# A change to a kernel

A Trainium2 kernel in raw Bass. Each change is traced through the code before it is run; then its result is given, and at the end why.

## The inputs

From the reference program:

~~~python
kernel_name = 'mk_cond_resid_d2_seqx_r4_e79b26'
~~~

The reference program's inputs, by name, type and shape:

~~~text
x: float32 [2, 1024, 256]
cond_1024: float32 [2, 256]
L0_cond_W_in: float32 [256, 256]
L0_cond_b_in: float32 [256]
L0_cond_Wih0: float32 [768, 256]
L0_cond_Whh0: float32 [768, 256]
L0_cond_bih0: float32 [768]
L0_cond_bhh0: float32 [768]
L0_cond_Wih1: float32 [768, 256]
L0_cond_Whh1: float32 [768, 256]
L0_cond_bih1: float32 [768]
L0_cond_bhh1: float32 [768]
L0_cond_W_out: float32 [256, 256]
L0_cond_b_out: float32 [256]
L0_cond_W_gate: float32 [256, 256]
L0_cond_b_gate: float32 [256]
L1_cond_router_W: float32 [512, 8]
L1_cond_router_bias: float32 [8]
L1_cond_w1: float32 [256, 512]
L1_cond_w3: float32 [256, 512]
L1_cond_w2: float32 [512, 256]
L1_cond_W1e: float32 [8, 256, 256]
L1_cond_W2e: float32 [8, 256, 256]
~~~

## The kernel

This version passes the check below.

~~~python
from contextlib import ExitStack
import concourse.bass as bass
from concourse import mybir
from concourse.alu_op_type import AluOpType as ALU
ACT = mybir.ActivationFunctionType
AX = mybir.AxisListType
F32 = mybir.dt.float32
P = 128
B, T, D = 2, 1024, 256
KT = D // P
NQ = 4
U = D // NQ
UB = U // 32
NGATE = 4
CH = 16
ROWS = CH * B
BODY = 4 * CH
LAG = CH + 3
ELT = 6
HELD = 3
PITCH = ROWS * UB * ELT
OWN = B * UB * ELT
DIAG = PITCH + OWN
HS, E, HE = 512, 8, 256
TB = 512
TG = BODY * B
MLAG = BODY + LAG + 4
SH = HS // P
UNITS = [("s", i) for i in range(SH)] + [("e", i) for i in range(E)]
TSTEP = 2 * BODY
HALF = TSTEP // 2
TURN_STEP = ("r", "n", "z")
ACT_STEP = ("r", "z", "n")
STATE_STEP = ("pre_n", "keep", "h")
def turn_at(j, gate):
    return len(TURN_STEP) * j + TURN_STEP.index(gate) + 1
def act_at(j, gate):
    return len(ACT_STEP) * j + ACT_STEP.index(gate) + 1
def state_at(j, what):
    return len(STATE_STEP) * j + STATE_STEP.index(what) + 1
def bias_placed(j):
    assert BIAS_STEPS[-1] + 1 < j
    return state_at(BIAS_STEPS[-1] + 1, "h")
BIAS_STEPS = range(1, 1 + NGATE)
def projection_pieces():
    return {8: (0, 0), 10: (0, 1), 1: (1, 0), 2: (1, 1)}
class Mixture:
    def __init__(self):
        self.ops = {k: [] for k in ("pe", "act", "dve", "pool")}
        self.when, self.value, self.engine = {}, {}, {}
    def add(self, engine, name, waits, issue, beside=False):
        pieces = projection_pieces()
        busy = lambda h: engine == "pe" and h % 2 == 0 and (h // 2 + MLAG) % CH in pieces
        last = self.ops[engine][-1][0] if self.ops[engine] else -1
        gap = lambda w: 2 if engine == "pe" and self.engine[w] in ("act", "pool") else 1
        h = max([self.when[w] + gap(w) for w in waits] + [last + (0 if beside else 1)])
        while busy(h):
            h += 1
        assert h < TSTEP, (name, h)
        done_before = [n for n, e in self.engine.items() if e == engine and self.when[n] // HALF == h // HALF]
        self.when[name], self.engine[name], self.value[name] = h, engine, len(done_before) + 1
        self.ops[engine].append((h, name, waits, issue))
    def half(self, name):
        return self.when[name] // HALF
    def total(self, engine, half):
        return sum(1 for n, e in self.engine.items() if e == engine and self.half(n) == half)
    def past_half(self, engine, half):
        mine = [o for o in self.ops[engine] if o[0] // HALF == half]
        late = [k for k, o in enumerate(mine) if any(self.half(w) != half for w in o[2])]
        if late or half == 0:
            k = max(late, default=0)
            return half, k + 1, mine[k][0]
        before = [o for o in self.ops[engine] if o[0] // HALF == half - 1]
        return half - 1, len(before), before[-1][0]
    def past_slot(self, half):
        return max(max(self.past_half(k, half)[2] for k in self.ops), half * HALF) // 2
def gru_moe_kernel(nc, a, out):
    with ExitStack() as ctx:
        def sb(name, *shape):
            return ctx.enter_context(nc.sbuf_tensor(name, list(shape), F32))
        def sem(name):
            return ctx.enter_context(nc.semaphore(name))
        w_in = sb("w_in", P, KT, D)
        w_x = [sb(f"w_x{l}", P, KT, NQ, 3 * U) for l in range(2)]
        w_h = [sb(f"w_h{l}", P, KT, NQ, 3 * U) for l in range(2)]
        biases = [sb(f"biases{l}", P, NGATE * U) for l in range(2)]
        w_out = sb("w_out", P, KT, D)
        w_gate = sb("w_gate", P, KT, D)
        w_r = sb("w_r", P, 2 * KT, E)
        w_1 = sb("w_1", P, KT, HS)
        w_3 = sb("w_3", P, KT, HS)
        w_2 = sb("w_2", P, SH, D)
        w_1e = sb("w_1e", P, E, KT, HE)
        w_2e = sb("w_2e", P, E, KT, D)
        b_in = sb("b_in", P, KT)
        b_out = sb("b_out", P, KT)
        b_gate = sb("b_gate", P, KT)
        b_r = sb("b_r", E, 1)
        cond = sb("cond", P, KT, B)
        ones = sb("ones", P, ROWS)
        x_t = sb("x_t", P, KT, T * B)
        mixed = sb("mixed", P, KT, T * B + ROWS)
        hist = sb("hist", P, KT, ROWS + T * B)
        w_b = [hist[:, 0, l * NQ * NGATE * U:(l + 1) * NQ * NGATE * U].rearrange("p (q u) -> p q u", q=NQ) for l in range(2)]
        in_bias = sb("in_bias", P, KT, B)
        gate_th = sb("gate_th", P, KT, B)
        gate1 = sb("gate1", P, KT, B)
        b_gate_half = sb("b_gate_half", P, KT)
        r_bias = sb("r_bias", E, B)
        stage = [sb(f"stage{l}", P, KT, ROWS) for l in range(2)]
        slots = [sb(f"slots{l}", P, CH * DIAG) for l in range(2)]
        r_pre = [sb(f"r_pre{l}", P, ROWS, UB) for l in range(2)]
        z_pre = [sb(f"z_pre{l}", P, ROWS, UB) for l in range(2)]
        n_first = [sb(f"n_first{l}", P, ROWS, UB, 3) for l in range(2)]
        n_second = [[sb(f"n_second{l}_{p}", P, ROWS, UB, 3) for p in range(2)] for l in range(2)]
        n_scan = [sb(f"n_scan{l}", P, B * UB, 3) for l in range(2)]
        z_th = [sb(f"z_th{l}", P, B * UB) for l in range(2)]
        gated = sb("gated", P, KT, TG)
        x2 = sb("x2", P, KT, TG)
        y = sb("y", P, KT, TG)
        NB = TG // 32
        score_th = sb("score_th", E, TG)
        scores = sb("scores", 32, 2, TG)
        by_tok = sb("by_tok", 32, 2, NB, 32)
        gt = sb("gt", 32, NB, E, E)
        ge = sb("ge", 32, NB, E, E)
        lower = sb("lower", 32, E, E)
        rank = sb("rank", 32, NB, E)
        mask = sb("mask", 32, NB, E)
        sel = sb("sel", 32, NB, E)
        denom = sb("denom", 32, NB)
        big = sb("big", 32, NB)
        recip = sb("recip", 32, NB)
        tie = sb("tie", 32, NB)
        comb = sb("comb", 32, NB, 32)
        comb_t = sb("comb_t", P, TG)
        pick = sb("pick", P, E, P)
        c_all = sb("c_all", P, E, TG)
        act_t = [sb(f"act_t{i}", P, KT, TG) for i in range(2)]
        mid = sb("mid", P, 2, TG)
        hid = [sb(f"hid{i}", P, KT, TG) for i in range(2)]
        banks = [ctx.enter_context(nc.psum_tensor(f"bank{i}", [P, 512], F32)) for i in range(8)]
        gates = [[banks[2 * l + p] for p in range(2)] for l in range(2)]
        acc = banks[4][:, 0:KT * TG].rearrange("p (m n) -> p m n", m=KT)
        ups = [banks[5 + i][:, 0:2 * TG].rearrange("p (m n) -> p m n", m=2) for i in range(2)]
        misc = banks[7][:, :].rearrange("p (m n) -> p m n", n=TG)
        s_ld = sem("s_ld")
        s_xld = [sem(f"s_xld{i}") for i in range(B * T // TB)]
        s_bld = sem("s_bld")
        s_wld = [sem(f"s_wld{l}") for l in range(2)]
        s_mld = sem("s_mld")
        s_set = sem("s_set")
        s_bias = sem("s_bias")
        s_pick = sem("s_pick")
        s_mps = sem("s_mps")
        s_cps = sem("s_cps")
        s_mix = sem("s_mix")
        s_gate = sem("s_gate")
        s_stg = sem("s_stg")
        s_bps = sem("s_bps")
        s_bsb = sem("s_bsb")
        s_x0 = sem("s_x0")
        s_hist = sem("s_hist")
        KINDS = ("pe", "turn", "act", "state", "pool", "x", "xn", "go")
        sets = [[{k: sem(f"s_{k}{l}_{p}") for k in KINDS} for p in range(2)] for l in range(2)]
        m_sets = [{k: sem(f"m_{k}_{p}") for k in ("pe", "dve", "act", "pool", "out", "go")} for p in range(2)]
        def numbers(semaphores):
            nums = [s.num for s in semaphores.values()]
            assert nums == list(range(nums[0], nums[0] + len(nums)))
            return range(nums[0], nums[0] + len(nums))
        first_loads = [(w_in, "w_in"), (b_in, "b_in"), (cond, "cond"), (w_gate, "w_gate"), (b_gate, "b_gate"), (w_r, "w_r")]
        gru_loads = [[(w_x[l], f"w_x{l}"), (w_h[l], f"w_h{l}")] for l in range(2)]
        late_loads = [(w_out, "w_out"), (w_1, "w_1"), (w_3, "w_3"), (w_2, "w_2"), (w_1e, "w_1e"), (w_2e, "w_2e"),
                      (b_out, "b_out"), (b_r, "b_r")]
        NTB = B * T // TB
        def load_x(sp, nb):
            sp.dma_start(x_t[:, :, nb * TB:(nb + 1) * TB], a["x_t"][:, :, nb * TB:(nb + 1) * TB]).then_inc(s_xld[nb], 16)
        def own_rows(j):
            return slice(B * j, B * j + B)
        def slot_cells(l, j, shift=0):
            return slots[l][:, j * DIAG + shift:j * DIAG + shift + OWN]
        def slot_part(l, j, e):
            return slots[l][:, j * DIAG + e:j * DIAG + OWN:ELT]
        def slot_tile(l, j, kt):
            at = j * PITCH + kt * ELT + HELD
            step = UB * ELT
            return slots[l][:, at:at + (B * (j + 1) - 1) * step + 1:step]
        def schedule(s0, n):
            for s in range(s0, s0 + n):
                yield s, (s if s < T else None), (s - LAG if 0 <= s - LAG < T else None)
        def mixing_at(s):
            i, kt = divmod(s - 1, KT)
            return (KT + i, kt) if s >= 1 and KT + i < NTB * KT else None
        def by_columns(pe, ps, w, x, start, stop):
            for g in range(NQ):
                strip = slice(32 * g, 32 * g + 32)
                mm = pe.matmul(ps[strip], w[:, strip], x, start=start, stop=stop, tile_position=(0, 32 * g),
                               skip_group_check=True)
            return mm
        def feature_tile(w, m):
            return w[:, m * P:(m + 1) * P]
        def mix_input(pe, i, kt):
            nb, m = divmod(i, KT)
            if kt == 0:
                if m == 0:
                    pe.wait_ge(s_xld[nb], 16)
                if i >= 4:
                    pe.wait_ge(s_mix, B * (i - 3))
            mm = by_columns(pe, banks[4 + i % 4][:], feature_tile(w_in[:, kt], m), x_t[:, kt, nb * TB:(nb + 1) * TB],
                            kt == 0, kt == KT - 1)
            if kt == KT - 1:
                mm.then_inc(s_mps, 1)
        def place_biases(pe, l):
            for p in range(2):
                for g in range(NQ):
                    mm = pe.matmul(gates[l][p][32 * g:32 * g + 32, 0:NGATE * U], ones[:, :], w_b[l][:, g, :], start=True, stop=False,
                                   tile_position=(0, 32 * g), skip_group_check=True)
            mm.then_inc(s_bps, 1)
        def project(pe, l, p, kt, last=None):
            for g in range(NQ):
                mm = pe.matmul(gates[l][p][32 * g:32 * g + 32, U:NGATE * U], stage[l][:, kt, :], w_x[l][:, kt, g, :],
                               start=False, stop=False, tile_position=(0, 32 * g), skip_group_check=True)
            if last is not None:
                mm.then_inc(last, 1)
        def recur(pe, l, t):
            p, j = t // CH % 2, t % CH
            s = sets[l][p]
            if j:
                pe.wait_ge(s["state"], state_at(j - 1, "h"))
            elif t >= CH:
                pe.wait_ge(sets[l][1 - p]["state"], state_at(CH - 1, "h"))
            if j == 0:
                pe.wait_ge(sets[l][1 - p]["xn"], 1)
            if j == CH - 1 and t < T - 1:
                pe.wait_ge(s["go"], 1)
            for kt in range(KT):
                for g in range(NQ):
                    mm = pe.matmul(gates[l][p][32 * g:32 * g + B * (j + 1), 0:3 * U], slot_tile(l, j, kt), w_h[l][:, kt, g, :],
                                   start=False, stop=False, tile_position=(0, 32 * g), skip_group_check=True)
            mm.then_inc(s["pe"], 1)
        def pe_slots(pe, s0, n, base):
            for s, t0, t1 in schedule(s0, n):
                c, j = divmod(s, CH)
                p = c % 2
                if t0 is not None:
                    recur(pe, 0, t0)
                if mixing_at(s):
                    mix_input(pe, *mixing_at(s))
                l, kt = projection_pieces().get(j, (None, None))
                if l == 1 and CH <= s < T + CH:
                    if kt == 0:
                        pe.wait_ge(sets[0][p]["pool"], 1)
                        if c == 1:
                            pe.wait_ge(s_wld[1], 16 * len(gru_loads[1]))
                        if c > 2:
                            pe.wait_ge(sets[1][p]["state"], bias_placed(j + CH - LAG % CH))
                    project(pe, 1, 1 - p, kt, sets[1][p]["x"] if kt == KT - 1 else None)
                if l == 0 and t0 is not None:
                    if kt == 0:
                        pe.wait_ge(sets[0][p]["pool"], 2)
                        if c:
                            pe.wait_ge(sets[0][p]["state"], bias_placed(j))
                    project(pe, 0, 1 - p, kt, sets[0][p]["x"] if kt == KT - 1 else None)
                mixture_at(pe, "pe", s, 0, base)
                if t1 is not None:
                    recur(pe, 1, t1)
                mixture_at(pe, "pe", s, 1, base)
        def blocks(ap):
            return ap.rearrange("p (b i) -> p b i", i=32)
        def turn_xn(v, l, p):
            v.transpose(n_second[l][p][:, :, :, 2].rearrange("p i b -> p b i"),
                        blocks(gates[l][p][:, 3 * U:4 * U])).then_inc(sets[l][1 - p]["xn"], 1)
        def dve_turn(v, l, t):
            p, j = t // CH % 2, t % CH
            s = sets[l][p]
            v.wait_ge(s["pe"], j + 1)
            if j == 0:
                v.wait_ge(sets[l][1 - p]["xn"], 1)
            if j == CH - 1 and t < T - 1:
                v.wait_ge(s["go"], 1)
            v.transpose(r_pre[l][:].rearrange("p i b -> p b i"), blocks(gates[l][p][:, 2 * U:3 * U])).then_inc(s["turn"], 1)
            v.transpose(n_first[l][:, :, :, 2].rearrange("p i b -> p b i"), blocks(gates[l][p][:, 0:U])).then_inc(s["turn"], 1)
            v.transpose(z_pre[l][:].rearrange("p i b -> p b i"), blocks(gates[l][p][:, U:2 * U])).then_inc(s["turn"], 1)
        def dve_n(v, l, t):
            p, j = t // CH % 2, t % CH
            s = sets[l][p]
            own = own_rows(j)
            v.wait_ge(s["act"], act_at(j, "r"))
            v.wait_ge(s["turn"], turn_at(j, "n"))
            v.tensor_tensor_scan(n_scan[l][:].rearrange("p c e -> p (c e)"), n_first[l][:, own].rearrange("p i b e -> p (i b e)"),
                                 n_second[l][p][:, own].rearrange("p i b e -> p (i b e)"), 0.0, ALU.mult, ALU.add)\
                .then_inc(s["state"], 1)
        def dve_keep(v, l, t):
            p, j = t // CH % 2, t % CH
            s = sets[l][p]
            v.wait_ge(s["act"], act_at(j, "z"))
            v.tensor_scalar(slot_part(l, j, HELD + 1), z_th[l][:], -0.5, 0.5, ALU.mult, ALU.add).then_inc(s["state"], 1)
        def dve_h(v, l, t):
            p, j = t // CH % 2, t % CH
            s = sets[l][p]
            v.wait_ge(s["act"], act_at(j, "n"))
            v.wait_ge(s["state"], state_at(j, "keep"))
            if j == 0:
                v.wait_ge(s["pool"], 1)
            v.tensor_tensor_scan(slot_cells(l, (j + 1) % CH), slot_cells(l, j, 1), slot_cells(l, j), 0.0, ALU.mult, ALU.add)\
                .then_inc(s["state"], 1)
        def dve_slots(v, s0, n, base):
            for s, t0, t1 in schedule(s0, n):
                c, j = divmod(s, CH)
                p = c % 2
                if 0 <= s - 1 - LAG < T:
                    dve_h(v, 1, s - 1 - LAG)
                if t0 is not None:
                    dve_turn(v, 0, t0)
                    dve_n(v, 0, t0)
                    if j == 12:
                        v.wait_ge(sets[0][p]["x"], 1)
                        turn_xn(v, 0, 1 - p)
                    dve_keep(v, 0, t0)
                mixture_at(v, "dve", s, 0, base)
                if CH <= s < T + CH and j == 2:
                    v.wait_ge(sets[1][p]["x"], 1)
                    turn_xn(v, 1, 1 - p)
                if t0 is not None:
                    dve_h(v, 0, t0)
                if t1 is not None:
                    dve_turn(v, 1, t1)
                    dve_n(v, 1, t1)
                    dve_keep(v, 1, t1)
                mixture_at(v, "dve", s, 1, base)
        def act_step(act, l, t):
            p, j = t // CH % 2, t % CH
            s = sets[l][p]
            own = own_rows(j)
            act.wait_ge(s["turn"], turn_at(j, "r"))
            if j == CH - 1 and t < T - 1:
                act.wait_ge(s["go"], 1)
            act.activation(n_second[l][p][:, own, :, 0], r_pre[l][:, own], ACT.Tanh, scale=0.5).then_inc(s["act"], 1)
            act.wait_ge(s["turn"], turn_at(j, "z"))
            act.activation(z_th[l][:].rearrange("p (i b) -> p i b", b=UB), z_pre[l][:, own], ACT.Tanh, scale=0.5).then_inc(s["act"], 1)
            act.wait_ge(s["state"], state_at(j, "pre_n"))
            act.activation(slot_part(l, j, HELD - 1), n_scan[l][:, :, 2], ACT.Tanh).then_inc(s["act"], 1)
            if CH <= t < T - CH and j in BIAS_STEPS:
                quarter = slice((j - BIAS_STEPS[0]) * U, (j - BIAS_STEPS[0] + 1) * U)
                act.activation(gates[l][1 - p][:, quarter], biases[l][:, quarter], ACT.Identity)
        def mixed_tanh(act, i):
            nb, m = divmod(i, KT)
            act.wait_ge(s_mps, i + 1)
            for b in range(B):
                act.activation(mixed[:, m, nb * TB + b:(nb + 1) * TB:B], banks[4 + i % 4][:, b::B], ACT.Tanh,
                               bias=in_bias[:, m, b:b + 1]).then_inc(s_mix, 1)
        def act_slots(act, s0, n, base):
            for s, t0, t1 in schedule(s0, n):
                if t0 is not None:
                    act_step(act, 0, t0)
                if mixing_at(s - 1) and mixing_at(s - 1)[1] == KT - 1:
                    mixed_tanh(act, mixing_at(s - 1)[0])
                mixture_at(act, "act", s, 0, base)
                if t1 is not None:
                    act_step(act, 1, t1)
                mixture_at(act, "act", s, 1, base)
        def read_out(pool, l, dst, done):
            by = slots[l][:].rearrange("p (j r) -> p j r", r=DIAG)
            view = dst.rearrange("p k (j b) -> p k j b", b=B)
            for kt in range(KT):
                own = by[:, :, 0:OWN].rearrange("p j (b k e) -> p j b k e", b=B, e=ELT)[:, :, :, kt, HELD]
                pool.tensor_copy(view[:, kt, 0:CH - 1], own[:, 1:CH])
                last = pool.tensor_copy(view[:, kt, CH - 1], own[:, 0])
            last.then_inc(done, 1)
        def pool_slots(pool, s0, n, base):
            for s, t0, t1 in schedule(s0, n):
                c, j = divmod(s, CH)
                p = c % 2
                if s == CH:
                    pool.wait_ge(s_mix, B * NTB * KT)
                if j == 0 and s <= T:
                    if s >= CH:
                        pool.wait_ge(sets[0][1 - p]["go"], 1)
                        pool.wait_ge(sets[0][1 - p]["state"], state_at(CH - 1, "h"))
                    read_out(pool, 0, stage[1][:], sets[0][p]["pool"])
                    if t0 is not None:
                        pool.tensor_copy(stage[0][:], mixed[:, :, bass.ds(base + (c + 1) * ROWS, ROWS)])\
                            .then_inc(sets[0][p]["pool"], 1)
                if t1 is not None and t1 % CH == 0:
                    cb = t1 // CH
                    pb = cb % 2
                    if t1 >= CH:
                        pool.wait_ge(sets[1][1 - pb]["go"], 1)
                        pool.wait_ge(sets[1][1 - pb]["state"], state_at(CH - 1, "h"))
                    read_out(pool, 1, hist[:, :, bass.ds(base + cb * ROWS, ROWS)], sets[1][pb]["pool"])
                if s == T + LAG:
                    pool.wait_ge(sets[1][1]["state"], state_at(CH - 1, "h"))
                    read_out(pool, 1, hist[:, :, T * B:], s_hist)
                mixture_at(pool, "pool", s, 0, base)
                mixture_at(pool, "pool", s, 1, base)
        def sp_slots(sp, s0, n, base):
            for s, t0, t1 in schedule(s0, n):
                for l, t in ((0, t0), (1, t1)):
                    if t is not None and t % CH == 0:
                        p = t // CH % 2
                        now = sets[l][p]
                        sp.wait_ge(now["pe"], 1)
                        sp.wait_ge(now["turn"], turn_at(0, "r"))
                        sp.wait_ge(now["act"], act_at(0, "r"))
                        sp.wait_ge(now["pool"], 2 - l)
                        sp.sem_clear(numbers(sets[l][1 - p]))
                        sp.sem_inc(now["go"], 1)
                m = s - MLAG
                if not 0 <= m < T:
                    continue
                for half in range(2):
                    if m % BODY != mix.past_slot(half):
                        continue
                    for k in mix.ops:
                        in_set, count, _ = mix.past_half(k, half)
                        sp.wait_ge(m_sets[in_set][k], count)
                    sp.sem_clear(numbers(m_sets[1 - half]))
                    sp.sem_inc(m_sets[half]["go"], 1)
                if m % BODY == mix.when["y1"] // 2:
                    sp.wait_ge(m_sets[1]["dve"], mix.value["y1"])
                    sp.dma_start(out[:, :, bass.ds(base + m // BODY * TG, TG)], y[:]).then_inc(m_sets[1]["out"], 16)
                    sp.wait_ge(m_sets[1]["out"], 16)
        mix = Mixture()
        def wait_for(eng, name):
            eng.wait_ge(m_sets[mix.half(name)][mix.engine[name]], mix.value[name])
        def mixture_at(eng, engine, s, part, base):
            m = s - MLAG
            if not 0 <= m < T:
                return
            group, h = m // BODY, m % BODY * 2 + part
            for at, name, waits, issue in mix.ops[engine]:
                if at != h:
                    continue
                for w in waits:
                    wait_for(eng, w)
                half = h // HALF
                if name == "out00" and group == 0:
                    eng.wait_ge(s_mld, 16 * len(late_loads))
                    eng.wait_ge(s_mix, B * NTB * KT)
                    eng.wait_ge(s_pick, 4)
                if name == "out00" and group > 0:
                    eng.wait_ge(m_sets[1]["dve"], mix.value["y1"])
                if name == "gated":
                    eng.wait_ge(*((sets[1][0]["pool"], 1) if group < T // BODY - 1 else (s_hist, 1)))
                if mix.value[name] == mix.total(engine, half) and (group, half) != (T // BODY - 1, 1):
                    eng.wait_ge(m_sets[half]["go"], 1)
                issue(eng, base + group * TG).then_inc(m_sets[half][engine], 1)
        def product(ps, w, x, start, stop):
            if ps.shape[0] < P:
                return lambda pe, col: pe.matmul(ps, w, x, start=start, stop=stop, skip_group_check=True)
            return lambda pe, col: by_columns(pe, ps, w, x, start, stop)
        gated4 = gated[:].rearrange("p k (t b) -> p k t b", b=B)
        mix.add("pool", "gated", (), lambda pool, col: pool.tensor_tensor(
            gated4, hist[:, :, bass.ds(col + ROWS, TG)].rearrange("p k (t b) -> p k t b", b=B),
            gate1[:].unsqueeze(2).to_broadcast([P, KT, BODY, B]), ALU.mult))
        for m in range(KT):
            for kt in range(KT):
                mix.add("pe", f"out{m}{kt}", ("gated",) if m == kt == 0 else (),
                        product(misc[:, m], feature_tile(w_out[:, kt], m), gated[:, kt], m == kt == 0, kt == KT - 1))
        for m in range(KT):
            mix.add("dve", f"x2{m}", (f"out{KT - 1}{KT - 1}",), lambda v, col, m=m: v.scalar_tensor_tensor(
                x2[:, m], misc[:, m], b_out[:, m:m + 1], x_t[:, m, bass.ds(col, TG)], ALU.add, ALU.add))
        for kt in range(KT):
            mix.add("pe", f"route{kt}", ("x21",), product(misc[0:E, 0], w_r[:, kt], x2[:, kt], kt == 0, kt == KT - 1), beside=kt > 0)
        for b in range(B):
            mix.add("act", f"score{b}", (f"route{KT - 1}",), lambda act, col, b=b: act.activation(
                score_th[:, b::B], misc[0:E, 0, b::B], ACT.Tanh, bias=r_bias[:, b:b + 1], scale=0.5))
        def up(u):
            kind, i = UNITS[u]
            free = () if u < 2 else (f"hid{u - 2}",)
            for h in range(2):
                for kt in range(KT):
                    if kind == "s":
                        w = feature_tile((w_1, w_3)[h][:, kt], i)
                    else:
                        w = feature_tile(w_1e[:, i, kt], h)
                    mix.add("pe", f"up{u}_{h}{kt}", free if h == kt == 0 else (),
                            product(ups[u % 2][:, h], w, x2[:, kt], h == kt == 0, kt == KT - 1))
        def nonlinear(u):
            kind, i = UNITS[u]
            bank, done = ups[u % 2], f"up{u}_{1}{KT - 1}"
            read = () if u < 2 else (f"hid{u - 2}",)
            if kind == "s":
                mix.add("act", f"act{u}", (done,) + read, lambda act, col: act.activation(
                    act_t[u % 2][:, 0], bank[:, 0], ACT.Tanh, scale=0.5))
                mix.add("dve", f"mid{u}", (f"act{u}",), lambda v, col: v.scalar_tensor_tensor(
                    mid[:, u % 2], act_t[u % 2][:, 0], 1.0, bank[:, 0], ALU.add, ALU.mult))
                freed = () if u < 2 else (f"down{u - 2}",)
                mix.add("dve", f"hid{u}", (f"mid{u}",) + freed, lambda v, col: v.scalar_tensor_tensor(
                    hid[u % 2][:, 0], mid[:, u % 2], 0.5, bank[:, 1], ALU.mult, ALU.mult))
            else:
                mix.add("act", f"act{u}", (done,) + read, lambda act, col: act.activation(
                    act_t[u % 2][:], bank[:, :], ACT.Gelu))
        def weigh(u):
            kind, i = UNITS[u]
            if kind == "e":
                mix.add("pool", f"hid{u}", (f"act{u}", f"down{u - 2}") + ((f"gates{i}",) if i < 2 else ()), lambda v, col: v.tensor_tensor(
                    hid[u % 2][:], act_t[u % 2][:], c_all[:, i].unsqueeze(1).to_broadcast([P, KT, TG]), ALU.mult))
        def down(u):
            kind, i = UNITS[u]
            tiles = [w_2[:, i]] if kind == "s" else [w_2e[:, i, kt] for kt in range(KT)]
            for k, w in enumerate(tiles):
                for m in range(KT):
                    last = k == len(tiles) - 1 and m == KT - 1
                    name = f"down{u}" if last else f"down{u}_{k}{m}"
                    mix.add("pe", name, (f"hid{u}",) if k == m == 0 else (),
                            product(acc[:, m], feature_tile(w, m), hid[u % 2][:, k], u == k == m == 0, u == len(UNITS) - 1 and last))
        mine = by_tok[:, 1, :, 0:E].unsqueeze(3).to_broadcast([32, NB, E, E])
        other = by_tok[:, 1, :, 0:E].unsqueeze(2).to_broadcast([32, NB, E, E])
        per_expert = [32, NB, E]
        flat = lambda t: t.rearrange("p n e -> p (n e)")
        ROUTE = [
            ("s", "score1", lambda v, col: v.tensor_scalar(scores[0:E, 0], score_th[:], 0.5, 0.5, ALU.mult, ALU.add)),
            ("s_bias", "s", lambda v, col: v.tensor_scalar(scores[0:E, 1], scores[0:E, 0], b_r[:, 0:1], None, ALU.add)),
            ("tok0", "s", lambda v, col: v.transpose(flat(by_tok[:, 0]), scores[:, 0])),
            ("tok1", "s_bias", lambda v, col: v.transpose(flat(by_tok[:, 1]), scores[:, 1])),
            *[(f"{name}{i}", "tok1", lambda v, col, t=t, op=op, n=slice(NB // 2 * i, NB // 2 * (i + 1)):
               v.tensor_tensor(t[:, n], other[:, n], mine[:, n], op))
              for name, t, op in (("gt", gt, ALU.is_gt), ("ge", ge, ALU.is_ge)) for i in range(2)],
            ("equal", "ge1", lambda v, col: v.tensor_tensor(ge[:], ge[:], gt[:], ALU.subtract)),
            ("before", "equal", lambda v, col: v.tensor_tensor(
                ge[:], ge[:], lower[:].unsqueeze(1).to_broadcast([32, NB, E, E]), ALU.mult)),
            ("count", "before", lambda v, col: v.tensor_tensor(gt[:], gt[:], ge[:], ALU.add)),
            ("rank4", "count", lambda v, col: v.tensor_tensor(gt[:, :, :, 0:4], gt[:, :, :, 0:4], gt[:, :, :, 4:8], ALU.add)),
            ("rank2", "rank4", lambda v, col: v.tensor_tensor(gt[:, :, :, 0:2], gt[:, :, :, 0:2], gt[:, :, :, 2:4], ALU.add)),
            ("rank", "rank2", lambda v, col: v.tensor_tensor(rank[:], gt[:, :, :, 0], gt[:, :, :, 1], ALU.add)),
            ("mask", "rank", lambda v, col: v.tensor_scalar(mask[:], rank[:], 1.5, None, ALU.is_lt)),
            ("sel", "mask", lambda v, col: v.tensor_tensor(sel[:], mask[:], by_tok[:, 0, :, 0:E], ALU.mult)),
            ("denom", "sel", lambda v, col: v.tensor_reduce(denom[:], sel[:], AX.X, ALU.add)),
            ("big", "denom", lambda v, col: v.tensor_scalar(big[:], denom[:], 1e-9, None, ALU.is_gt)),
            ("dplus", "denom", lambda v, col: v.tensor_scalar(denom[:], denom[:], 1e-9, None, ALU.add)),
            ("recip", "dplus", lambda v, col: v.reciprocal(recip[:], denom[:])),
            ("tie", "big", lambda v, col: v.tensor_scalar(tie[:], big[:], -0.5, 0.5, ALU.mult, ALU.add)),
            ("scale", "recip", lambda v, col: v.tensor_tensor(recip[:], recip[:], big[:], ALU.mult)),
            ("w_tie", "tie", lambda v, col: v.tensor_tensor(mask[:], mask[:], tie[:].unsqueeze(2).to_broadcast(per_expert), ALU.mult)),
            ("w_sel", "scale", lambda v, col: v.tensor_tensor(sel[:], sel[:], recip[:].unsqueeze(2).to_broadcast(per_expert), ALU.mult)),
            ("comb", "w_sel", lambda v, col: v.tensor_tensor(comb[:, :, 0:E], sel[:], mask[:], ALU.add)),
            ("comb_t", "comb", lambda v, col: v.transpose(comb_t[0:32], flat(comb[:]))),
        ]
        ON_POOL = ("equal", "before", "count", "rank4", "rank2", "rank", "sel", "scale", "w_tie", "w_sel", "comb")
        def route(n):
            for _ in range(n):
                name, after, issue = ROUTE.pop(0)
                engine = "pool" if name in ON_POOL else "dve"
                mix.add(engine, name, (after,), issue, beside=name in ("tok0", "dplus", "tie", "w_tie"))
        for u in range(SH):
            up(u)
            if u >= 1:
                nonlinear(u - 1)
            route(3)
            if u >= 2:
                down(u - 2)
        nonlinear(SH - 1)
        route(len(ROUTE))
        down(SH - 2)
        down(SH - 1)
        for q in range(2):
            up(SH + q)
        for q in range(2):
            for i in range(4):
                mix.add("pe", f"spread{q}{i}", (f"gates{q - 1}",) if q and i == 0 else ("comb_t",) if i == 0 else (),
                        product(misc[:, i], pick[:, 4 * q + i], comb_t[:], i == 0, True))
            mix.add("act", f"gates{q}", (f"spread{q}3",), lambda act, col, q=q: act.activation(
                c_all[:, 4 * q:4 * q + 4], misc[:, :], ACT.Identity))
            if q == 0:
                nonlinear(SH)
        for u in range(SH + 2, len(UNITS) + 2):
            weigh(u - 2)
            if u - 1 < len(UNITS):
                nonlinear(u - 1)
            down(u - 2)
            if u < len(UNITS):
                up(u)
        for m in range(KT):
            mix.add("dve", f"y{m}", (f"down{len(UNITS) - 1}",), lambda v, col, m=m: v.scalar_tensor_tensor(
                y[:, m], acc[:, m], 1.0 / 3.0, x2[:, m], ALU.mult, ALU.add))
        END = T + MLAG + 1
        def run(eng, slots_of):
            slots_of(eng, 0, 2 * BODY, 0)
            with eng.Fori(0, T // BODY - 2) as k:
                slots_of(eng, 2 * BODY, BODY, k * (BODY * B))
            slots_of(eng, T, END - T, 0)
        block = ctx.enter_context(nc.Block())
        NSET = 10
        @block.sync
        def _(sp):
            for t, name in first_loads:
                sp.dma_start(t[:], a[name]).then_inc(s_ld, 16)
            load_x(sp, 0)
            for t, name in gru_loads[0]:
                sp.dma_start(t[:], a[name]).then_inc(s_wld[0], 16)
            sp.wait_ge(s_set, 2)
            for l in range(2):
                sp.dma_start(w_b[l][0:1, :, U:NGATE * U], a[f"b_x{l}"]).then_inc(s_bld, 16)
                sp.dma_start(w_b[l][1:2, :, 0:3 * U], a[f"b_h{l}"]).then_inc(s_bld, 16)
            for nb in range(1, NTB):
                load_x(sp, nb)
            for t, name in gru_loads[1]:
                sp.dma_start(t[:], a[name]).then_inc(s_wld[1], 16)
            for t, name in late_loads:
                sp.dma_start(t[:], a[name]).then_inc(s_mld, 16)
            run(sp, sp_slots)
        @block.tensor
        def _(pe):
            pe.wait_ge(s_ld, 16 * len(first_loads))
            for m in range(KT):
                for kt in range(KT):
                    pe.matmul(banks[0][:, B * m:B * m + B], feature_tile(w_gate[:, kt], m), cond[:, kt, :],
                              start=(kt == 0), stop=(kt == KT - 1))
            for kt in range(KT):
                mm = pe.matmul(banks[1][0:E, 0:B], w_r[:, KT + kt, :], cond[:, kt, :], start=(kt == 0), stop=(kt == KT - 1))
            mm.then_inc(s_cps, 1)
            for i in range(KT):
                for kt in range(KT):
                    mix_input(pe, i, kt)
            pe.wait_ge(s_bld, 16 * 4)
            pe.wait_ge(s_gate, KT + 1)
            for l in range(2):
                place_biases(pe, l)
            pe.wait_ge(s_bsb, 1)
            pe.wait_ge(s_wld[0], 16 * len(gru_loads[0]))
            pe.wait_ge(s_stg, 1)
            for kt in range(KT):
                project(pe, 0, 0, kt, s_x0 if kt == KT - 1 else None)
            run(pe, pe_slots)
        @block.vector
        def _(v):
            for l in range(2):
                v.memset(w_b[l][:], 0.0).then_inc(s_set, 1)
            v.memset(ones[:], 1.0).then_inc(s_set, 1)
            for l in range(2):
                v.memset(n_first[l][:, :, :, 0], 0.0)
                v.memset(n_first[l][:, :, :, 1], 0.5)
                for p in range(2):
                    last = v.memset(n_second[l][p][:, :, :, 1], 0.5)
            last.then_inc(s_set, 1)
            v.wait_ge(s_ld, 16 * len(first_loads))
            v.tensor_scalar(b_gate_half[:], b_gate[:], 0.5, None, ALU.mult)
            for b in range(B):
                last = v.tensor_tensor(in_bias[:, :, b], b_in[:], cond[:, :, b], ALU.add)
            last.then_inc(s_bias, 1)
            v.memset(slots[0][:], 0.0).then_inc(s_set, 1)
            v.wait_ge(s_set, 5)
            v.memset(slot_part(0, 0, 1), -1.0).then_inc(s_set, 1)
            v.memset(scores[:], 0.0).then_inc(s_set, 1)
            v.memset(comb[:], 0.0).then_inc(s_set, 1)
            v.memset(comb_t[:], 0.0).then_inc(s_set, 1)
            for e in range(E):
                for o in range(E):
                    v.memset(lower[:, e, o:o + 1], 1.0 if o < e else 0.0)
            v.memset(mixed[:, :, T * B:], 0.0).then_inc(s_set, 1)
            v.wait_ge(s_gate, KT + 1)
            v.tensor_scalar(gate1[:], gate_th[:], 0.5, 1.5, ALU.mult, ALU.add).then_inc(s_bias, 1)
            for l in range(2):
                v.wait_ge(s_bps, l + 1)
                v.tensor_copy(biases[l][:], gates[l][0][:, 0:NGATE * U]).then_inc(s_bsb, 1)
            v.wait_ge(s_x0, 1)
            turn_xn(v, 0, 0)
            run(v, dve_slots)
        @block.scalar
        def _(act):
            act.wait_ge(s_bias, 1)
            act.wait_ge(s_cps, 1)
            for m in range(KT):
                act.activation(gate_th[:, m, :], banks[0][:, B * m:B * m + B], ACT.Tanh, bias=b_gate_half[:, m:m + 1], scale=0.5)\
                   .then_inc(s_gate, 1)
            act.activation(r_bias[:], banks[1][0:E, 0:B], ACT.Identity, scale=0.5).then_inc(s_gate, 1)
            for i in range(KT):
                mixed_tanh(act, i)
            act.wait_ge(s_gate, KT + 1)
            run(act, act_slots)
        @block.gpsimd
        def _(pool):
            pool.memset(slots[1][:], 0.0).then_inc(s_pick, 1)
            pool.memset(pick[:], 0.0).then_inc(s_pick, 1)
            pool.wait_ge(s_pick, 2)
            pool.memset(slot_part(1, 0, 1), -1.0).then_inc(s_pick, 1)
            pool.affine_select(out=pick[:], in_=pick[:], compare_op=ALU.not_equal, fill=1.0, base=0,
                               pattern=[[-1, E], [0, P]], channel_multiplier=1).then_inc(s_pick, 1)
            pool.wait_ge(s_pick, 4)
            pool.wait_ge(s_set, NSET)
            pool.wait_ge(s_mix, B * KT)
            pool.tensor_copy(stage[0][:], mixed[:, :, 0:ROWS]).then_inc(s_stg, 1)
            pool.wait_ge(s_bias, 2)
            pool.wait_ge(s_x0, 1)
            run(pool, pool_slots)
def _gate_columns(w, order):
    import numpy as np
    g = w.reshape((3, NQ, U) + w.shape[1:])
    g = np.stack([g[i] for i in order], axis=1)
    return np.moveaxis(g.reshape((NQ, 3 * U) + w.shape[1:]), (0, 1), (-2, -1))
def _state_rows(w):
    return w.reshape((NQ, UB, 32) + w.shape[1:]).swapaxes(1, 2).reshape((P, KT) + w.shape[1:])
def _rows(w):
    return w.reshape((-1, P) + w.shape[1:]).swapaxes(0, 1)
def kernel(**inputs):
    import numpy as np
    import concourse.bacc as bacc
    from concourse.bass_utils import run_bass_kernel_spmd
    i = {k: np.asarray(v) for k, v in inputs.items()}
    R, Z, N = 0, 1, 2
    tok = lambda v: v.transpose(2, 1, 0).reshape(D, T * B)
    arrays = {
        "x_t": _rows(tok(i["x"])), "cond": _rows(i["cond_1024"].T),
        "w_in": _rows(i["L0_cond_W_in"].T), "b_in": _rows(i["L0_cond_b_in"]),
        "w_out": _state_rows(i["L0_cond_W_out"].T), "b_out": _rows(i["L0_cond_b_out"]),
        "w_gate": _rows(_state_rows(i["L0_cond_W_gate"]).swapaxes(0, 1).reshape(D, D).T),
        "b_gate": _state_rows(i["L0_cond_b_gate"]),
        "w_r": _rows(i["L1_cond_router_W"]), "b_r": i["L1_cond_router_bias"].reshape(E, 1),
        "w_1": _rows(i["L1_cond_w1"]), "w_3": _rows(i["L1_cond_w3"]), "w_2": _rows(i["L1_cond_w2"]),
        "w_1e": i["L1_cond_W1e"].reshape(E, KT, P, HE).transpose(2, 0, 1, 3),
        "w_2e": i["L1_cond_W2e"].reshape(E, KT, P, D).transpose(2, 0, 1, 3),
    }
    for l in range(2):
        rows = _state_rows if l else _rows
        arrays[f"w_x{l}"] = rows(_gate_columns(i[f"L0_cond_Wih{l}"], (Z, R, N)))
        arrays[f"w_h{l}"] = _state_rows(_gate_columns(i[f"L0_cond_Whh{l}"], (N, Z, R)))
        arrays[f"b_x{l}"] = _gate_columns(i[f"L0_cond_bih{l}"], (Z, R, N))[None]
        arrays[f"b_h{l}"] = _gate_columns(i[f"L0_cond_bhh{l}"], (N, Z, R))[None]
    arrays = {k: np.ascontiguousarray(v) for k, v in arrays.items()}
    nc = bacc.Bacc("TRN2", target_bir_lowering=False, num_devices=1)
    a = {k: nc.dram_tensor(f"in_{k}", v.shape, F32, kind="ExternalInput").ap() for k, v in arrays.items()}
    out = nc.dram_tensor("out_y", (P, KT, T * B), F32, kind="ExternalOutput").ap()
    gru_moe_kernel(nc, a, out)
    r = run_bass_kernel_spmd(nc, [{f"in_{k}": v for k, v in arrays.items()}], core_ids=[0])
    y = r.results[0]["out_y"]
    return y.reshape(P, KT, T, B).transpose(3, 2, 1, 0).reshape(B, T, D)
~~~

## The check

Each version is built for the chip and then run in the instruction-level simulator with its race detector on. The run must end, and the outputs must be finite and agree with the reference within bounds. A version can fail by a data race, a semaphore race, a deadlock, NaN or inf, wrong values, a read of memory that it has not written, or a refusal by the build. The simulator fills memory that was never written with NaN and refuses most reads of bytes that still belong to an earlier tile. The race detector takes semaphore waits and drains, with what follows from them, as order. Queue order serves between TensorE's matmuls and transposes, except in the row-tile case below; on another engine it does not order a compute instruction's write after an earlier compute instruction's read, whatever the distance. It also counts as data races, when nothing orders them, two engines on one PSUM bank and 32-partition quadrant, reads included; two matmuls from different row tiles of one tiling mode into one bank and quadrant; and two Pool instructions in which different Q7 cores both read or both write the same 16 partitions, the cores being counted from each operand's start partition. A wait on an engine's compute instruction covers its earlier compute instructions. Most reads of SBUF or PSUM bytes last written under another tensor's name are refused, padding included.

## Change 1, to the kernel above

~~~diff
--- before.py
+++ after.py
@@ -576,10 +576,7 @@
                 y[:, m], acc[:, m], 1.0 / 3.0, x2[:, m], ALU.mult, ALU.add))
         END = T + MLAG + 1
         def run(eng, slots_of):
-            slots_of(eng, 0, 2 * BODY, 0)
-            with eng.Fori(0, T // BODY - 2) as k:
-                slots_of(eng, 2 * BODY, BODY, k * (BODY * B))
-            slots_of(eng, T, END - T, 0)
+            slots_of(eng, 0, END, 0)
         block = ctx.enter_context(nc.Block())
         NSET = 10
         @block.sync
~~~

### Trace

1. The diff has one hunk, in `run`. It removes the prologue call (s 0..127, base 0), the `Fori` of T//BODY-2 = 14 trips (s 128..191, base k*128) and the tail (s 1024..1110). In their place is one unrolled pass over s 0..1110 with base 0. It touches no buffer, bank or semaphore directly; it changes the s, t0, t1, c and group seen for real slots 128..1023.

2. Do indices survive? A loop trip k used `base` = 128k with virtual s; one step is B = 2 columns, so 64 steps are 128 columns. `mixed[:, :, bass.ds(base + (c + 1) * ROWS, ROWS)]` at c = 63 starts at 64*32 = 2048 and ends at 2080, the size of `mixed`. `hist` at cb*ROWS and the mixture at `base + group * TG` agree too, for instance virtual group 1 on trip 13 against real group 14. Parities agree since BODY/CH = 4 is even. Addresses close.

3. Which conditions depend on absolute s? `mixing_at` is only for s 1..12; `s == CH`, `c == 1` and `c > 2` are settled before 128. Mixture m reaches 936 at s = 1023, group 14, so the last-group tests remain in the old tail. Two tests do change, both near T for layer 0: `t < T - CH` and `t < T - 1`. Layer 1 reaches only t1 = 1004 by s = 1023, so it is unaffected.

4. `if CH <= t < T - CH and j in BIAS_STEPS` was true on virtual t 176..191 and is now false for t0 = 1008..1023. ScalarE no longer places biases in `gates[0][0]` during chunk 63. The projection at j = 8 and 10 with `start=False` then adds onto old finite contents. Does any output use it? It would serve chunk 64 of layer 0, which does not exist; `turn_xn` only moves it to `n_second`. PE still waits `bias_placed(j)` on `state`, so bank order against VectorE reads stands. Closed.

5. `if j == CH - 1 and t < T - 1: ...wait_ge(s["go"], 1)` appears in `recur`, `dve_turn` and `act_step`. Previously the last loop trip ended at virtual t = 191, so all three waited. Now t0 = 1023 equals T-1 and all three drop the wait on `sets[0][1]["go"]`. What did that wait order? At s = 1008 SP waits on set 1, executes `sp.sem_clear(numbers(sets[l][1 - p]))`, clearing set 0 of layer 0, then increments that `go`.

6. Is set 0 of layer 0 used after s = 1008? Yes. At s = 1024 (c = 64, p = 0) Pool waits `sets[0][1]["go"]`, and `read_out(pool, 0, stage[1][:], sets[0][p]["pool"])` increments `sets[0][0]["pool"]`. At s = 1025, j = 1, PE executes `pe.wait_ge(sets[0][p]["pool"], 1)` on that semaphore. During chunk 62 it had reached 2. Pool's increment is ordered after the clear; PE's wait needs an order of its own, as the old value 2 also meets it.

7. Does PE learn of the clear another way before s = 1025?
   - Layer 0 steps 1009..1023 wait only on pe, turn, act and state of set 1, and on its `pool`, which Pool raises at s = 1008 after chunk 62's `go`.
   - Layer 1's `go` waited on at t1 = 991 (s = 1010) was raised at s = 995. The next, raised at s = 1011, is waited on at t1 = 1007, s = 1026: one slot late.
   - The mixture at s = 1008 has m%64 = 25. Half 0's `go` is raised near m%64 = 5 or 6, before s = 1008. Half 1's is raised from s = 1015 on, but waited on only by each engine's last op of that half, well after m%64 = 42.
   - Any mixture op of Pool behind its go wait at s = 1024 is at h = 82 or later, and PE takes Pool results two half-slots later, at h = 84 or beyond. That is in slot 1025 after the projection wait, which precedes `mixture_at(pe, "pe", s, 0, base)`.
   No path remains.

8. Does layer 1 in the old tail show the same hazard harmless? At t1 = 1023 it also skips `go`, but nothing waits on the cleared `sets[1][0]` afterwards; Pool waits on `sets[1][1]["state"]`. Layer 0 differs because `pool` of set 0 is still waited on.

9. Weighing: values would probably be right, since SP normally clears about sixteen slots earlier and nothing deadlocks. But the clear of `sets[0][0]` is unordered with PE's wait at s = 1025, which chunk 62's increments could satisfy. Forecast: a semaphore race, on a structural gap rather than on timing.

Verdict before the run: it fails with a semaphore race (chance of passing: 10 in 100).

### Result

The version failed with a semaphore race.

~~~text
SemaphoreRace: PE (I-27331) waits for semaphore $125 s_pool0_0 >= 1 but is not ordered after SP (I-1049) (cleared it to 0), which can make it false again: on hardware the wait may pass before that, after it, or never.
~~~

## Trying a fix

Steps 5 to 7 found it: PE's wait for `s_pool0_0` >= 1 at s = 1025 is unordered with SP's clear at s = 1008, because `t < T - 1` drops layer 0's `go` wait at t0 = 1023. Restoring that wait for layer 0 in all three readers supplies the order.

~~~diff
--- before.py
+++ after.py
@@ -232,5 +232,5 @@
             if j == 0:
                 pe.wait_ge(sets[l][1 - p]["xn"], 1)
-            if j == CH - 1 and t < T - 1:
+            if j == CH - 1 and (l == 0 or t < T - 1):
                 pe.wait_ge(s["go"], 1)
             for kt in range(KT):
@@ -277,5 +277,5 @@
             if j == 0:
                 v.wait_ge(sets[l][1 - p]["xn"], 1)
-            if j == CH - 1 and t < T - 1:
+            if j == CH - 1 and (l == 0 or t < T - 1):
                 v.wait_ge(s["go"], 1)
             v.transpose(r_pre[l][:].rearrange("p i b -> p b i"), blocks(gates[l][p][:, 2 * U:3 * U])).then_inc(s["turn"], 1)
@@ -334,5 +334,5 @@
             own = own_rows(j)
             act.wait_ge(s["turn"], turn_at(j, "r"))
-            if j == CH - 1 and t < T - 1:
+            if j == CH - 1 and (l == 0 or t < T - 1):
                 act.wait_ge(s["go"], 1)
             act.activation(n_second[l][p][:, own, :, 0], r_pre[l][:, own], ACT.Tanh, scale=0.5).then_inc(s["act"], 1)
~~~

PE now waits at s = 1023 for the `go` that SP raises after its clear, so the wait at s = 1025 follows the clear. SP needs only step 1008's counts, so no deadlock arises, and these are the waits the last loop trip made. The remaining difference is the omitted bias placement at t0 = 1009 to 1012, whose projection no output uses. A fault hidden there is a small risk. Chance of passing: 93 in 100.

The patched version passed the check.

The run confirms that no fault remains in the simulator (the patched version was not run on a chip). The patch cures the fault and keeps the unrolling, but "in all three readers" asks too much: after t0 = 1023 neither VectorE nor ScalarE waits on `sets[0][0]`, so by the code the hunk in `recur` is enough. The other two are redundant: at t0 = 1023 VectorE first waits for the `pe` count of a matmul that PE issues after its own wait on `go`, and ScalarE first waits for VectorE's `turn`.

## Why change 1 failed

The rule, a later wait ordered after a clear that can undo it, comes from the message. Before the change, t0 = 1023 was virtual t = 191, so `t < T - 1` held.

On a chip nothing in the code forbids a stale pass, which would let `project` read `stage[1]` before Pool refills it. SP would have to lag about 17 slots (not run), so harm is possible but unproven.

The trace in hindsight. The forecast was right, with the right cause. Steps 5 to 7 decided it.

Step 1 is false in "one unrolled pass over s 0..1110" and "the tail (s 1024..1110)": MLAG = 64 + 19 + 4 = 87, END = 1024 + 87 + 1 = 1112, so the last slot is 1111. Nothing later depends on it. Its "for real slots 128..1023" also takes in 128..191, which trip 0 ran with the same s and base 0; the indices differ only for 192..1023.

Step 4's "was true on virtual t 176..191" is false for the test it quotes: `j in BIAS_STEPS` admits only j = 1 to 4, so the test held at virtual t 177..180 alone, and the placements now left out are those at t0 = 1009 to 1012. Its conclusion stands.

Step 7's "near m%64 = 5 or 6" and "well after m%64 = 42" are estimates of the mixture timetable, not worked out; the message settles that no such path orders PE. Its "wait only on pe, turn, act and state of set 1, and on its `pool`" leaves out VectorE's wait on `x` of set 1 at s = 1020; PE raises that one, so it carries no order from SP. The pass of the patched version bears out, in the simulator, step 4's conclusion that the omitted bias placement does no harm.

To carry over. When a loop with virtual indices is unrolled, re-evaluate each end-of-range test such as `t < T - 1` at the real last indices, and for every wait it now drops, check whether that wait was the only order between a clear and a later wait or increment on a cleared semaphore, by that engine or by one that it leads.
